# A change to a kernel

A Trainium2 kernel in Tile for eight cores. Each change is traced through the code before it is run; then its result is given, and at the end why.

## The reference

~~~python
import numpy as np
import jax
import jax.numpy as jnp
def _softmax(x, axis=-1):
    return jax.nn.softmax(x, axis=axis)
def _gelu(x):
    return jax.nn.gelu(x, approximate=True)
def _silu(x):
    return jax.nn.silu(x)
def _sigmoid(x):
    return jax.nn.sigmoid(x)
def _layernorm(x, axis=-1, eps=1e-05):
    m = jnp.mean(x, axis=axis, keepdims=True)
    v = jnp.var(x, axis=axis, keepdims=True)
    return (x - m) / jnp.sqrt(v + eps)
def _scatter_add(tgt, idx, src, axis=0):
    return tgt.at[idx].add(src)
def _segment_sum(src, seg, n):
    return jax.ops.segment_sum(src, seg, n)
kernel_name = 'mk_sandwich_d1_jaxref_r8_28b76e'
def setup_float32(seed: int=0):
    np.random.seed(seed)
    _w = jnp.asarray
    def _L0_attn_setup():
        import jax, jax.numpy as jnp
        import numpy as np
        N_HEAD = 32
        ROPE_BASE = 10000.0
        def _rope_cos_sin(T, n_elem, dtype):
            theta = 1.0 / ROPE_BASE ** (jnp.arange(0, n_elem, 2, dtype=dtype) / n_elem)
            seq_idx = jnp.arange(T, dtype=dtype)
            idx_theta = jnp.outer(seq_idx, theta)
            idx_theta2 = jnp.concatenate([idx_theta, idx_theta], axis=-1)
            return (jnp.cos(idx_theta2), jnp.sin(idx_theta2))
        def _apply_rope(x, cos, sin):
            d2 = x.shape[-1] // 2
            rot = jnp.concatenate([-x[..., d2:], x[..., :d2]], axis=-1)
            return x * cos + rot * sin
        key = jax.random.key(0)
        k1, k2, k3, k4 = jax.random.split(key, 4)
        B, T, C = (1, 256, 512)
        s_in = 1.0 / np.sqrt(C)
        return {'x': jax.random.normal(k1, (B, T, C), jnp.float32), 'w_attn': jax.random.normal(k2, (3 * C, C), jnp.float32) * s_in, 'w_proj': jax.random.normal(k3, (C, C), jnp.float32) * s_in, 'adapter_wte': jax.random.normal(k4, (10, C), jnp.float32), 'gating': jnp.ones((1,), jnp.float32)}
    _L0_attn_in = _L0_attn_setup()
    def _L0_ffn_setup():
        import jax, jax.numpy as jnp
        import numpy as np
        D = 512
        F = 1376
        B, S = (4, 256)
        key = jax.random.key(0)
        k_x, k_g, k_u, k_d = jax.random.split(key, 4)
        scale = 0.02
        return {'x': jax.random.normal(k_x, (B, S, D), dtype=jnp.float32), 'W_gate': jax.random.normal(k_g, (F, D), dtype=jnp.float32) * scale, 'W_up': jax.random.normal(k_u, (F, D), dtype=jnp.float32) * scale, 'W_down': jax.random.normal(k_d, (D, F), dtype=jnp.float32) * scale}
    _L0_ffn_in = _L0_ffn_setup()
    _d = {'L0_attn_x': _L0_attn_in['x'], 'L0_attn_w_attn': _L0_attn_in['w_attn'], 'L0_attn_w_proj': _L0_attn_in['w_proj'], 'L0_attn_adapter_wte': _L0_attn_in['adapter_wte'], 'L0_attn_gating': _L0_attn_in['gating'], 'L0_ffn_W_gate': _L0_ffn_in['W_gate'], 'L0_ffn_W_up': _L0_ffn_in['W_up'], 'L0_ffn_W_down': _L0_ffn_in['W_down']}
    _x0 = _d['L0_attn_x']
    _d['L0_attn_x'] = jax.random.normal(jax.random.fold_in(jax.random.key(0), 1), (2, 1024, 512), dtype=_x0.dtype)
    del _x0
    return _d
def reference_float32(L0_attn_x, L0_attn_w_attn, L0_attn_w_proj, L0_attn_adapter_wte, L0_attn_gating, L0_ffn_W_gate, L0_ffn_W_up, L0_ffn_W_down):
    def _L0_attn_ref(x, w_attn, w_proj, adapter_wte, gating):
        import jax, jax.numpy as jnp
        import numpy as np
        N_HEAD = 32
        ROPE_BASE = 10000.0
        def _rope_cos_sin(T, n_elem, dtype):
            theta = 1.0 / ROPE_BASE ** (jnp.arange(0, n_elem, 2, dtype=dtype) / n_elem)
            seq_idx = jnp.arange(T, dtype=dtype)
            idx_theta = jnp.outer(seq_idx, theta)
            idx_theta2 = jnp.concatenate([idx_theta, idx_theta], axis=-1)
            return (jnp.cos(idx_theta2), jnp.sin(idx_theta2))
        def _apply_rope(x, cos, sin):
            d2 = x.shape[-1] // 2
            rot = jnp.concatenate([-x[..., d2:], x[..., :d2]], axis=-1)
            return x * cos + rot * sin
        B, T, C = x.shape
        H = N_HEAD
        hd = C // H
        qkv = jnp.einsum('btc,oc->bto', x, w_attn)
        q, k, v = jnp.split(qkv, 3, axis=-1)
        q = q.reshape(B, T, H, hd).transpose(0, 2, 1, 3)
        k = k.reshape(B, T, H, hd).transpose(0, 2, 1, 3)
        v = v.reshape(B, T, H, hd).transpose(0, 2, 1, 3)
        cos, sin = _rope_cos_sin(T, hd, x.dtype)
        q = _apply_rope(q, cos, sin)
        k = _apply_rope(k, cos, sin)
        scores = jnp.einsum('bhqd,bhkd->bhqk', q, k) / jnp.sqrt(jnp.asarray(hd, x.dtype))
        causal = jnp.tril(jnp.ones((T, T), bool))
        scores = jnp.where(causal, scores, jnp.asarray(-jnp.inf, x.dtype))
        attn = jax.nn.softmax(scores, axis=-1)
        y = jnp.einsum('bhqk,bhkd->bhqd', attn, v)
        aT = adapter_wte.shape[0]
        prefix = adapter_wte[None]
        aqkv = jnp.einsum('btc,oc->bto', prefix, w_attn)
        _, ak, av = jnp.split(aqkv, 3, axis=-1)
        ak = ak.reshape(1, aT, H, hd).transpose(0, 2, 1, 3)
        av = av.reshape(1, aT, H, hd).transpose(0, 2, 1, 3)
        ascores = jnp.einsum('bhqd,xhkd->bhqk', q, ak) / jnp.sqrt(jnp.asarray(C, x.dtype))
        ascores = gating[0] * jax.nn.softmax(ascores.astype(jnp.float32), axis=-1).astype(q.dtype)
        y = y + jnp.einsum('bhqk,xhkd->bhqd', ascores, av)
        y = y.transpose(0, 2, 1, 3).reshape(B, T, C)
        return jnp.einsum('btc,oc->bto', y, w_proj)
    def _L0_ffn_ref(x, W_gate, W_up, W_down):
        import jax, jax.numpy as jnp
        import numpy as np
        D = 512
        F = 1376
        B, S = (4, 256)
        out_shape = x.shape[:-1] + (W_down.shape[0],)
        xt = x.reshape(-1, x.shape[-1])
        up = xt @ W_up.T
        gate = jax.nn.silu(xt @ W_gate.T)
        y = gate * up @ W_down.T
        return y.reshape(out_shape)
    x = L0_attn_x
    x = x + _layernorm(_L0_attn_ref(_layernorm(x, axis=-1), L0_attn_w_attn, L0_attn_w_proj, L0_attn_adapter_wte, L0_attn_gating), axis=-1)
    x = x + _layernorm(_L0_ffn_ref(_layernorm(x, axis=-1), L0_ffn_W_gate, L0_ffn_W_up, L0_ffn_W_down), axis=-1)
    return x
_drawn_inputs = setup_float32
def setup_float32(seed=0):
    import zlib
    import numpy as np
    out = dict(_drawn_inputs(seed))
    spreads = {}
    factors = {}
    for name, (base, spread) in spreads.items():
        noise = np.random.default_rng([zlib.crc32(name.encode()), seed]).standard_normal(out[name].shape)
        drawn = base * np.exp(spread * noise) if base else spread * noise
        out[name] = jnp.asarray(drawn.astype(out[name].dtype))
    for name, factor in factors.items():
        out[name] = (out[name] * factor).astype(out[name].dtype)
    return out
def setup_inputs():
    return {k: jnp.asarray(v).astype(jnp.bfloat16) for k, v in setup_float32(0).items()}
def reference(**inputs):
    out = reference_float32(**{k: v.astype(jnp.float32) for k, v in inputs.items()})
    return jax.tree.map(lambda v: v.astype(jnp.bfloat16), out)
~~~

## The kernel

This version passes the check below.

~~~python
from contextlib import ExitStack
import numpy as np
import ml_dtypes
import concourse.bass as bass
from concourse import mybir
BF = mybir.dt.bfloat16
F32 = mybir.dt.float32
ACTF = mybir.ActivationFunctionType
ALU = mybir.AluOpType
AX = mybir.AxisListType
T = 1024
C = 512
HD = 16
NH = 8
AT = 10
FH = 688
EXCH = [(0, 512), (512, 512)]
GQ = 256
def input_shard_spec():
    return {
        "L0_attn_w_proj": (("core_a", "core_b", "hbm"), None),
        "L0_ffn_W_gate": ("core_a", ("core_b", "hbm")),
        "L0_ffn_W_up": ("core_a", ("core_b", "hbm")),
        "L0_ffn_W_down": (("core_a", "core_b", "hbm"), None),
    }
def _constants():
    bf = ml_dtypes.bfloat16
    theta = 1.0 / 10000.0 ** (np.arange(0, HD, 2, dtype=np.float32) / HD)
    ang = np.outer(np.arange(T, dtype=np.float32), theta)
    ang = np.concatenate([ang, ang], axis=1).T
    cos = np.tile(np.cos(ang), (NH, 1)).astype(bf)
    sin = np.tile(np.sin(ang), (NH, 1)).astype(bf)
    rot = np.zeros((128, 128), np.float32)
    for h in range(NH):
        for d in range(8):
            rot[h * HD + d + 8, h * HD + d] = -1.0
            rot[h * HD + d, h * HD + d + 8] = 1.0
    p = np.arange(128)
    pos = p // HD
    head = 4 * (pos // 2 % 2) + 2 * (pos // 4) + pos % 2
    small = np.zeros((128, 32), np.float32)
    for m in range(4):
        small[:, 24 + m] = pos % 4 == m
    for h in range(NH):
        small[:, 8 + h] = head == h
        small[:80, 16 + h] = p[:80] // AT == h
    small[:, 2] = 1e-5
    small[:, 3] = -0.5
    sq = np.concatenate([np.eye(128), rot], axis=1).astype(bf)
    return np.concatenate([cos, sin], axis=1), sq, small
def kernel(tc, ins, outs):
    nc = tc.nc
    pid = nc.partition_id()
    batch = pid // 4
    hg = pid % 4
    trig_np, sq_np, small_np = _constants()
    trig_d = nc.inline_tensor(trig_np, name="trig")
    sq_d = nc.inline_tensor(sq_np, name="sqc")
    small_d = nc.inline_tensor(small_np, name="smallc")
    x = ins["L0_attn_x"]
    w_attn = ins["L0_attn_w_attn"]
    w_proj = ins["L0_attn_w_proj"]
    wte = ins["L0_attn_adapter_wte"]
    gating = ins["L0_attn_gating"]
    Wg = ins["L0_ffn_W_gate"]
    Wu = ins["L0_ffn_W_up"]
    Wd = ins["L0_ffn_W_down"]
    out = outs[0]
    groups = [list(range(8))]
    V, G, A, PE = nc.vector, nc.gpsimd, nc.scalar, nc.tensor
    ET = mybir.EngineType
    st = ExitStack()
    with st:
        cst = st.enter_context(tc.sbuf_pool(name="cst", bufs=1))
        wk = st.enter_context(tc.sbuf_pool(name="wk", bufs=2))
        pS = st.enter_context(tc.psum_pool(name="pS", bufs=2))
        pY = st.enter_context(tc.psum_pool(name="pY", bufs=1))
        pM = st.enter_context(tc.psum_pool(name="pM", bufs=3))
        st.enter_context(tc.manual_schedule(engines={ET.PE, ET.Activation, ET.DVE, ET.SP, ET.Pool}))
        def ctile(shape, dt, name):
            return cst.tile(shape, dt, name=name)
        xres = [ctile([128, C], BF, f"xres{e}") for e in range(2)]
        def load_x(e, eng):
            eng.dma_start(out=xres[e][:], in_=x[:, bass.ds(pid * 64 + 512 * e, 64), :])
        def load_w(i, eng):
            rows = w_attn[bass.ds(hg * 128 + i * C, 128), :]
            eng.dma_start(out=wat[:, i, :], in_=rows)
        sq = ctile([128, 256], BF, "sq")
        small = ctile([128, 32], F32, "small")
        wat = ctile([128, 3, C], BF, "wat")
        trig = ctile([128, 2, T], BF, "trig")
        trig_src = trig_d[:, :].rearrange("p (a t) -> p a t", a=2)
        wte8 = ctile([80, C], BF, "wte8")
        gt = ctile([80, 1], BF, "gt")
        wpn = ctile([64, C], BF, "wpn")
        wdn = ctile([64, 2 * FH], BF, "wdn")
        wdl = ctile([64, 96], BF, "wdl")
        wgu = ctile([128, 2, 6, 128], BF, "wgu")
        load_x(0, nc.sync)
        nc.scalar.dma_start(out=sq[:], in_=sq_d[:, :])
        load_w(0, nc.scalar)
        load_x(1, nc.sync)
        load_w(1, nc.scalar)
        load_w(2, nc.sync)
        nc.gpsimd.dma_start(out=small[:], in_=small_d[:, :])
        nc.scalar.dma_start(out=trig[:, :, 0:512], in_=trig_src[:, :, 0:512])
        nc.sync.dma_start(out=wpn[:], in_=w_proj[:, :])
        nc.sync.dma_start(out=wdn[:], in_=Wd[:, :])
        nc.sync.dma_start(out=wdl[:].rearrange("p (a f) -> p a f", a=2),
                          in_=Wd[:, :].rearrange("p (a f) -> p a f", a=2)[:, :, 640:688])
        for i, w in enumerate((Wg, Wu)):
            nc.sync.dma_start(out=wgu[:, i, 0:5, :], in_=w[0:640, :].rearrange("(t p) c -> p t c", p=128))
            nc.sync.dma_start(out=wgu[0:48, i, 5, :], in_=w[640:688, :])
        nc.sync.dma_start(out=trig[:, :, 512:T], in_=trig_src[:, :, 512:T])
        nc.gpsimd.dma_start(out=wte8[:], in_=wte[None, :, :].broadcast_to([NH, AT, C]))
        nc.gpsimd.dma_start(out=gt[:], in_=gating[None, :].broadcast_to([80, 1]))
        xTr = [ctile([128, 8, 4, 64], BF, f"xTr{e}") for e in range(2)]
        wpdall = ctile([128, 8, 15, 64], BF, "wpdall")
        wgall = ctile([128, 8, 2, FH], BF, "wgall")
        rcs = [ctile([128, 8, nq // 8], BF, f"rc{e}") for e, (q0, nq) in enumerate(EXCH)]
        oalls = [ctile([nq // 4, 8, C], BF, f"oall{e}") for e, (q0, nq) in enumerate(EXCH)]
        shared = [t[:] for t in xTr + [wpdall, wgall] + rcs + oalls]
        cx = st.enter_context(tc.collective(replica_groups=groups, shared_outs=shared, sems=len(shared)))
        sems = dict(zip([ap.tensor.name for ap in shared], cx.sems))
        incs = {}
        def send(dst, dst_ap, src, **pattern):
            k = dst[:].tensor.name
            incs[k] = cx.remote_dma_broadcast_einops(dst_ap, src, remote_sem=sems[k], **pattern)
        def arrive(dst):
            k = dst[:].tensor.name
            cx.wait_inc(sems[k], incs[k], acquire=[dst[:]])
        A2A = dict(rearrange="R p (S t) -> S p R t")
        AG = dict(repeat="R p f -> S p R f")
        ident = sq[:, 0:128]
        rotT = sq[:, 128:256]
        mhalf = small[:, 3:4]
        wm = ctile([128, 256], BF, "wm")
        V.memset(wm[:], 0.0)
        zero = ctile([128, 128], BF, "zero")
        G.memset(zero[:], 0.0)
        va = ctile([128, 8, NH, 32], BF, "va")
        G.memset(va[:], 1.0)
        wpd = ctile([128, 15, 64], BF, "wpd")
        V.memset(wpd[96:128, 14, :], 0.0)
        junk = ctile([128, 8], BF, "junk")
        A.activation(junk[:], wm[:, 0:8], ACTF.Exp)
        ps = pM.tile([128, 256], F32, name="ps_warm", tag="m")
        for i in range(20):
            PE.matmul(ps[:], wm[:, 0:128], wm[:], start=True, stop=True)
        def warm(k, n=256):
            ps = pM.tile([128, 256], F32, name="ps_warm", tag="m")
            for i in range(k):
                PE.matmul(ps[:, 0:n], wm[:, 0:128], wm[:, 0:n], start=True, stop=True)
        def rstd_of(rs, var, n, p=128):
            V.tensor_scalar(rs, var, 1e-5, None, ALU.add)
            G.tensor_tensor(rs, rs, mhalf[0:p, :].broadcast_to([p, n]), ALU.pow)
        waT = ctile([128, 3, 4, 128], BF, "waT")
        def attn_weight(i):
            ps = pM.tile([128, 4, 128], BF, name="ps_wa", tag="m")
            for cc in range(4):
                o = ps[:, cc, :]
                if i < 2:
                    o = o.rearrange("p (r h e) -> p h r e", r=2, h=2)
                PE.transpose(o, wat[:, i, cc * 128:(cc + 1) * 128], ident)
            A.copy(waT[:, i, :, :], ps[:])
        xTs = [ctile([128, 2, 4, 4, 64], BF, f"xTs{e}") for e in range(2)]
        qk = ctile([128, 2, T], BF, "qk")
        kT = ctile([128, 4, T], BF, "kT")
        def stat_rows(src, n):
            s6 = wk.tile([128, 6], F32, name="s6", bufs=4)
            mv = wk.tile([128, 2], F32, name="mvt", bufs=4)
            rs = wk.tile([128, 1], F32, name="rst", bufs=4)
            V.bn_stats(s6[0:n, :], src)
            V.bn_aggr(mv[0:n, :], s6[0:n, :])
            rstd_of(rs[0:n, :], mv[0:n, 1:2], 1, n)
            return mv, rs
        def tokens(e, mv, rs):
            xn = wk.tile([128, C], BF, name="xn")
            V.tensor_scalar(xn[:], xres[e][:], mv[:, 0:1], rs[:], ALU.subtract, ALU.mult)
            for b in range(2):
                ps = pM.tile([128, 4, 64], BF, name="ps_xt", tag="m")
                for cc in range(4):
                    PE.transpose(ps[:, cc, :], xn[64 * b:64 * b + 64, cc * 128:(cc + 1) * 128],
                                 ident[64 * b:64 * b + 64, 64 * b:64 * b + 64])
                (A.copy if b else V.tensor_copy)(
                    xTs[e][:, b, :, :, :], ps[:, None, :, :].broadcast_to([128, 4, 4, 64]))
            send(xTr[e], xTr[e][:].rearrange("p r a t -> p r (a t)"), xTs[e][:].rearrange("p b s a t -> p (b s a t)"),
                 **A2A)
        def quarter(qt, act=False):
            copy = A.copy if act else V.tensor_copy
            xr, r0 = xTr[qt // 2], 4 * (qt % 2)
            sl = slice(qt * 256, qt * 256 + 256)
            ps = pM.tile([128, 2, 256], F32, name="ps_qk", tag="m")
            for i in range(2):
                for cc in range(4):
                    PE.matmul(ps[:, i, :], waT[:, i, cc, :], xr[:, r0:r0 + 4, cc, :], start=cc == 0, stop=cc == 3)
            yield
            raw = wk.tile([128, 2, 256], BF, name="raw")
            copy(raw[:], ps[:])
            t1 = wk.tile([128, 2, 256], BF, name="t1")
            t2 = wk.tile([128, 2, 256], BF, name="t2")
            V.tensor_tensor(t1[:], raw[:], trig[:, 0:1, sl].broadcast_to([128, 2, 256]), ALU.mult)
            yield
            ps = pM.tile([128, 2, 256], F32, name="ps_rot", tag="m")
            PE.matmul(ps[:].rearrange("p i t -> p (i t)"), rotT, raw[:].rearrange("p i t -> p (i t)"), start=True,
                      stop=True)
            yield
            V.tensor_tensor(t2[:], ps[:], trig[:, 1:2, sl].broadcast_to([128, 2, 256]), ALU.mult)
            V.tensor_tensor(qk[:, :, sl], t1[:], t2[:], ALU.add)
            for m in range(4):
                V.tensor_scalar(kT[:, m, sl], qk[:, 1, sl], small[:, 24 + m:25 + m], None, ALU.mult)
            yield
            ps = pM.tile([128, 2, NH, HD], F32, name="ps_v", tag="m")
            for t in range(2):
                for cc in range(4):
                    for b in range(2):
                        PE.matmul(ps[64 * b:64 * b + 64, t, :, :], xr[:, r0 + 2 * t + b, cc, :], waT[:, 2, cc, :],
                                  start=cc == 0, stop=cc == 3)
            yield
            copy(va[:, qt * 2:qt * 2 + 2, :, 0:HD], ps[:])
            yield
        akb = ctile([128, NH, AT], BF, "akb")
        avb = ctile([80, NH, 32], BF, "avb")
        def adapter():
            wteT = ctile([128, 4, 80], BF, "wteT")
            ps = pM.tile([128, 4, 80], BF, name="ps_wte", tag="m")
            for cc in range(4):
                PE.transpose(ps[:, cc, :], wte8[:, cc * 128:(cc + 1) * 128], ident[0:80, 0:80])
            A.copy(wteT[:], ps[:])
            hmg = ctile([80, NH], F32, "hmg")
            V.tensor_scalar(hmg[:], small[0:80, 16:24], gt[:], None, ALU.mult)
            G.memset(avb[:], 0.0)
            V.tensor_copy(avb[:, :, HD], small[0:80, 16:24])
            ps = pM.tile([128, 512], F32, name="ps_ak", tag="m")
            for cc in range(4):
                PE.matmul(ps[:, 0:AT], waT[:, 1, cc, :], wteT[:, cc, 0:AT], start=cc == 0, stop=cc == 3)
            V.tensor_tensor(akb[:], ps[:, None, 0:AT].broadcast_to([128, NH, AT]),
                            small[:, 8:16].unsqueeze(2).broadcast_to([128, NH, AT]), ALU.mult)
            ps = pM.tile([128, 512], F32, name="ps_av", tag="m")
            for cc in range(4):
                PE.matmul(ps[0:80, 0:128], wteT[:, cc, :], waT[:, 2, cc, :], start=cc == 0, stop=cc == 3)
            V.tensor_tensor(avb[:, :, 0:HD], ps[0:80, 0:128].rearrange("p (h d) -> p h d", h=NH),
                            hmg[:].unsqueeze(2).broadcast_to([80, NH, HD]), ALU.mult)
        wgT = ctile([128, 2, FH], BF, "wgT")
        wgl = ctile([128, 4, 2, 2, 48], BF, "wgl")
        def chunk_in(c):
            if c < 10:
                f0 = (c // 5) * FH + (c % 5) * 128
                return wdn[:, f0:f0 + 128]
            return wdl[:]
        def wpd_part():
            ps = pM.tile([128, 16, 64], BF, name="ps_wpd", tag="m")
            for cc in range(4):
                PE.transpose(ps[:, cc, :], wpn[:, cc * 128:(cc + 1) * 128], ident[0:64, 0:64])
            for c in range(11):
                np_ = 128 if c < 10 else 96
                PE.transpose(ps[0:np_, 4 + c, :], chunk_in(c), ident[0:64, 0:64])
            V.tensor_copy(wpd[:, 0:14, :], ps[:, 0:14, :])
            V.tensor_copy(wpd[0:96, 14, :], ps[0:96, 14, :])
            send(wpdall, wpdall[:].rearrange("p r a b -> p r (a b)"), wpd[:].rearrange("p a b -> p (a b)"), **AG)
        def wgu_part():
            for i in range(2):
                ps = pM.tile([128, FH], BF, name="ps_wg", tag="m")
                for c in range(6):
                    k = 128 if c < 5 else 48
                    PE.transpose(ps[:, c * 128:c * 128 + k], wgu[0:k, i, c, :], ident[0:k, 0:k])
                (A.copy if i else V.tensor_copy)(wgT[:, i, :], ps[:])
                yield
            send(wgall, wgall[:].rearrange("p r a b -> p r (a b)"), wgT[:].rearrange("p a b -> p (a b)"), **AG)
            yield
        def ffn_arrive():
            arrive(wpdall)
            arrive(wgall)
            G.tensor_copy(wgl[:].rearrange("p g u b f -> p (g u) b f"),
                          wgall[:, :, :, 640:688].rearrange("p (b g) u f -> p (g u) b f", b=2))
        yTs = [ctile([128, nq], BF, f"yT{e}") for e, (q0, nq) in enumerate(EXCH)]
        ycur = {}
        def width(g, j):
            return GQ if j <= 2 * g else 128
        def scores(g, j, hf):
            n = width(g, j)
            qs = g * GQ + GQ - n
            s = pS.tile([128, 2, 2, 256], F32, name="s")
            for eo in range(2):
                for r in range(2):
                    rr = 64 * r
                    PE.matmul(s[:, r, eo, 0:n], kT[rr:rr + 64, 2 * hf + eo, j * 128:(j + 1) * 128],
                              qk[rr:rr + 64, 0, qs:qs + n], start=eo == 0, stop=True, skip_group_check=True)
            return s
        def expo(g, j, hf, s):
            n = width(g, j)
            pt = wk.tile([128, 4, 256], BF, name="pt", bufs=6)
            A.activation(pt[:, :, 0:n], s[:, :, :, 0:n].rearrange("p a b n -> p (a b) n"), ACTF.Exp, scale=0.25)
            if j >= 2 * g:
                d = pt[:, :, 0:128]
                G.affine_select(d, d, pattern=[[0, 4], [1, 128]], compare_op=ALU.is_ge, fill=0.0, base=0,
                                channel_multiplier=-1)
            return pt
        def adapter_part(g):
            sa = pM.tile([128, 512], F32, name="sa", tag="m")
            PE.matmul(sa[0:80, 0:GQ], akb[:], qk[:, 0, g * GQ:g * GQ + GQ], start=True, stop=True)
            pa = wk.tile([80, GQ], BF, name="pa")
            A.activation(pa[:], sa[0:80, 0:GQ], ACTF.Exp, scale=float(1.0 / np.sqrt(C)))
            yield
            ya = pM.tile([128, 2, GQ], F32, name="ya", tag="m")
            for hf in range(2):
                for r in range(4):
                    PE.matmul(ya[32 * r:32 * r + 32, hf, :], avb[:, 4 * hf + r, :], pa[:], start=hf == 0, stop=True,
                              skip_group_check=True)
            yield
            V.tensor_copy(yraw[g][:, 1, :, :], ya[:])
            yield
        def av(g, j, hf, pt):
            n = width(g, j)
            if j == 0 and hf == 0:
                ycur[g] = pY.tile([128, 2, GQ], F32, name="y")
            y = ycur[g]
            for r in range(4):
                PE.matmul(y[32 * r:32 * r + 32, hf, GQ - n:GQ], va[:, j, 4 * hf + r, :], pt[:, r, 0:n],
                          start=j == 0 and hf == 0, stop=True, skip_group_check=True)
        yraw = {}
        def finish_y(g):
            q0 = g * GQ
            raw = yraw.pop(g)
            yp = pM.tile([128, 32, 32], BF, name="yp", tag="m")
            for u in range(2):
                for a in range(2):
                    for eo in range(2):
                        k = 4 * (4 * u + 2 * a + eo)
                        PE.transpose(yp[:, k:k + 4, :].rearrange("p r d -> p (r d)"),
                                     raw[:, a, eo, u * 128:u * 128 + 128], ident)
            rd = wk.tile([128, 32], F32, name="rd")
            yn = wk.tile([128, 2, 2, 8, HD], BF, name="yn")
            V.reciprocal(rd[:], yp[:, :, HD])
            V.tensor_tensor(yn[:].rearrange("p u a h d -> p (u a h) d"), yp[:, :, 0:HD],
                            rd[:].unsqueeze(2).broadcast_to([128, 32, HD]), ALU.mult)
            yy = wk.tile([128, 2, 8, HD], BF, name="yy")
            V.tensor_tensor(yy[:], yn[:, :, 0, :, :], yn[:, :, 1, :, :], ALU.add)
            yield
            ps = pM.tile([128, 2, 128], BF, name="ps_yt", tag="m")
            for u in range(2):
                PE.transpose(ps[:, u, :], yy[:, u, :, :].rearrange("p h d -> p (h d)"), ident)
            for e, (e0, nq) in enumerate(EXCH):
                if e0 <= q0 < e0 + nq:
                    V.tensor_copy(yTs[e][:, q0 - e0:q0 - e0 + GQ], ps[:].rearrange("p u n -> p (u n)"))
                    if q0 + GQ == e0 + nq:
                        send(rcs[e], rcs[e][:], yTs[e][:], **A2A)
                        tails.append(layer_tail(e))
            yield
        def layer_tail(e):
            q0, nq = EXCH[e]
            t = nq // 8
            n = 2 * t
            fin = e == 1
            if not fin:
                yield
                yield
                ffn_arrive()
            arrive(rcs[e])
            rc = rcs[e]
            ps = pM.tile([128, 512], F32, name="ps_pr", tag="m")
            for cc in range(4):
                for b in range(2):
                    PE.matmul(ps[b * t:(b + 1) * t, :], rc[:, 4 * b + cc, :], wpdall[:, :, cc, :],
                              start=cc == 0, stop=cc == 3)
            mv, rs = stat_rows(ps[0:n, :], n)
            yield
            x1 = wk.tile([128, C], F32, name="x1")
            V.scalar_tensor_tensor(x1[:], ps[:], rs[:], xres[e][:], ALU.mult, ALU.add)
            shift = wk.tile([128, 1], F32, name="shift")
            V.tensor_tensor(shift[:], mv[:, 0:1], rs[:], ALU.mult)
            mv, rs = stat_rows(x1[0:n, :], n)
            yield
            x1s = wk.tile([128, C], F32, name="x1s")
            G.tensor_tensor(x1s[:], x1[:], shift[:].broadcast_to([128, C]), ALU.subtract)
            yield
            xm = wk.tile([128, C], BF, name="xm")
            V.tensor_scalar(xm[0:n, :], x1[0:n, :], mv[0:n, 0:1], rs[0:n, :], ALU.subtract, ALU.mult)
            yield
            ps = pM.tile([128, 4, 128], BF, name="ps_xt2", tag="m")
            for cc in range(4):
                PE.transpose(ps[:, cc, 0:n], xm[0:n, cc * 128:(cc + 1) * 128], ident[0:n, 0:n])
            x2T = wk.tile([128, 4, 128], BF, name="x2T")
            V.tensor_copy(x2T[:, :, 0:n], ps[:, :, 0:n])
            yield
            hT = wk.tile([128, 11, 128], BF, name="hT")
            def gate_up(c0, ps, gus=(0, 1)):
                ncn = min(2, 11 - c0)
                np_ = 128 if c0 < 10 else 96
                for gu in gus:
                    for ci in range(ncn):
                        c = c0 + ci
                        for cc in range(4):
                            if c < 10:
                                f0 = (c % 5) * 128
                                lhs = wgall[:, cc + 4 * (c // 5), gu, f0:f0 + 128]
                            else:
                                lhs = wgl[:, cc, gu, :, :].rearrange("p b f -> p (b f)")
                            PE.matmul(ps[0:np_, gu, ci, 0:n], lhs, x2T[:, cc, 0:n], start=cc == 0, stop=cc == 3)
            def silu(c0, ps):
                ncn = min(2, 11 - c0)
                np_ = 128 if c0 < 10 else 96
                sg = wk.tile([128, 2, 128], F32, name="sg")
                A.activation(sg[0:np_, 0:ncn, 0:n], ps[0:np_, 0, 0:ncn, 0:n], ACTF.Silu)
                V.tensor_tensor(hT[0:np_, c0:c0 + ncn, 0:n], sg[0:np_, 0:ncn, 0:n], ps[0:np_, 1, 0:ncn, 0:n], ALU.mult)
            def silu_act(c0, ps):
                ncn = min(2, 11 - c0)
                np_ = 128 if c0 < 10 else 96
                th = wk.tile([128, 2, 128], BF, name="th")
                A.activation(th[0:np_, 0:ncn, 0:n], ps[0:np_, 0, 0:ncn, 0:n], ACTF.Tanh, scale=0.5)
                return th
            def silu_dve(c0, ps, th):
                ncn = min(2, 11 - c0)
                np_ = 128 if c0 < 10 else 96
                sg = wk.tile([128, 2, 128], F32, name="sg")
                V.scalar_tensor_tensor(sg[0:np_, 0:ncn, 0:n], th[0:np_, 0:ncn, 0:n], 1.0, ps[0:np_, 0, 0:ncn, 0:n],
                                       ALU.add, ALU.mult)
                V.scalar_tensor_tensor(hT[0:np_, c0:c0 + ncn, 0:n], sg[0:np_, 0:ncn, 0:n], 0.5,
                                       ps[0:np_, 1, 0:ncn, 0:n], ALU.mult, ALU.mult)
            def down(c0, ps):
                for c in range(c0, min(11, c0 + 2)):
                    np_ = 128 if c < 10 else 96
                    PE.matmul(ps[0:n, :], hT[0:np_, c, 0:n], wpdall[0:np_, :, 4 + c, :], start=c == 0, stop=c == 10)
            def gu_tile():
                return pM.tile([128, 2, 2, 128], F32, name="ps_gu", tag="m")
            if fin:
                pd = pY.tile([128, 512], F32, name="y")
                for c0 in range(0, 14, 2):
                    if c0 < 11:
                        pg = gu_tile()
                        gate_up(c0, pg)
                        silu(c0, pg)
                    if c0 >= 4:
                        down(c0 - 4, pd)
                down(10, pd)
                ps = pd
            else:
                old = None
                for c0 in range(0, 11, 2):
                    pg = gu_tile()
                    gate_up(c0, pg, (0,))
                    if old:
                        silu_dve(*old)
                    yield
                    gate_up(c0, pg, (1,))
                    old = (c0, pg, silu_act(c0, pg))
                    yield
                silu_dve(*old)
                yield
                ps = pM.tile([128, 512], F32, name="ps_dn", tag="m")
                for c0 in range(0, 11, 2):
                    down(c0, ps)
                    yield
            mv, rs = stat_rows(ps[0:n, :], n)
            yield
            fn = wk.tile([128, C], F32, name="fn")
            V.tensor_scalar(fn[0:n, :], ps[0:n, :], mv[0:n, 0:1], rs[0:n, :], ALU.subtract, ALU.mult)
            ot = ctile([n, C], BF, f"ot{e}")
            V.tensor_tensor(ot[:], fn[0:n, :], x1s[0:n, :], ALU.add)
            oall = oalls[e]
            send(oall, oall[:], ot[:], **AG)
            yield
            yield
            arrive(oall)
            for b in range(2):
                nc.sync.dma_start(out=out[b, q0:q0 + nq, :].rearrange("(s i) c -> i s c", s=8),
                                  in_=oall[b * t:(b + 1) * t, :, :])
            yield
        mv0, rs0 = stat_rows(xres[0][:], 128)
        attn_weight(0)
        mv1, rs1 = stat_rows(xres[1][:], 128)
        warm(6)
        tokens(0, mv0, rs0)
        attn_weight(1)
        warm(4)
        tokens(1, mv1, rs1)
        attn_weight(2)
        wpd_part()
        warm(7)
        arrive(xTr[0])
        for _ in quarter(0, True):
            pass
        chunks = [(g, j, hf) for g in range(4) for j in range(2 * g + 2) for hf in range(2)]
        first = {g: chunks.index((g, 0, 0)) for g in range(4)}
        last = {g: max(i for i, c in enumerate(chunks) if c[0] == g) for g in range(4)}
        ready = {0}
        def rest():
            yield from quarter(1)
            ready.add(1)
            arrive(xTr[1])
            yield from wgu_part()
            for qt in range(2, 4):
                yield from quarter(qt)
                ready.add(qt)
        adq, fins, tails, base = [], [], [], [rest()]
        def step(q):
            while q:
                try:
                    next(q[0])
                    return True
                except StopIteration:
                    q.pop(0)
            return False
        def begin(g):
            yraw[g] = wk.tile([128, 2, 2, GQ], BF, name="yraw")
            adq.append(adapter_part(g))
        def ahead(i):
            if i >= len(chunks):
                return
            g = chunks[i][0]
            if i == first[g] and g:
                while g not in ready:
                    step(base)
                begin(g)
            ss[i] = scores(*chunks[i])
        def late(k):
            if k < 0:
                return
            g, j, hf = chunks[k]
            av(g, j, hf, pts.pop(k))
            if k == last[g]:
                V.tensor_copy(yraw[g][:, 0, :, :], ycur.pop(g)[:])
                fins.append(finish_y(g))
        ss, pts = {}, {}
        ahead(0)
        pts[0] = expo(*chunks[0], ss.pop(0))
        adapter()
        begin(0)
        for i in range(0, len(chunks) + 2, 2):
            ahead(i + 1)
            if i and i < len(chunks):
                pts[i] = expo(*chunks[i], ss.pop(i))
            late(i - 2)
            late(i - 1)
            if i + 1 < len(chunks):
                ahead(i + 2)
                pts[i + 1] = expo(*chunks[i + 1], ss.pop(i + 1))
            if ycur:
                y = list(ycur.values())[0]
                PE.matmul(y[:, 0, :], zero[:], wm[:], start=False, stop=True, skip_group_check=True)
            step(adq)
            step(fins)
            step(tails)
            if not (step(base) and step(base)):
                step(tails)
        while step(fins) or step(tails):
            pass
~~~

## The check

Each version is built for the chip and then run in the instruction-level simulator with its race detector on. The run must end, and the outputs must be finite and agree with the reference within bounds. A version can fail by a data race, a semaphore race, a deadlock, NaN or inf, wrong values, a read of memory that it has not written, or a refusal by the build. The simulator fills memory that was never written with NaN and refuses most reads of bytes that still belong to an earlier tile. Tile gives a tile its slot at its first write; tiles of one tag take their slots in the order in which the code first writes them, while other ready work may be reordered; a deadlock over slots is found when the kernel is built.

## Change 1, to the kernel above

~~~diff
--- before.py
+++ after.py
@@ -336,7 +336,7 @@
                             rd[:].unsqueeze(2).broadcast_to([128, 32, HD]), ALU.mult)
             yy = wk.tile([128, 2, 8, HD], BF, name="yy")
             V.tensor_tensor(yy[:], yn[:, :, 0, :, :], yn[:, :, 1, :, :], ALU.add)
-            yield
+            yield 1
             ps = pM.tile([128, 2, 128], BF, name="ps_yt", tag="m")
             for u in range(2):
                 PE.transpose(ps[:, u, :], yy[:, u, :, :].rearrange("p h d -> p (h d)"), ident)
@@ -353,8 +353,7 @@
             n = 2 * t
             fin = e == 1
             if not fin:
-                yield
-                yield
+                yield 2
                 ffn_arrive()
             arrive(rcs[e])
             rc = rcs[e]
@@ -364,25 +363,24 @@
                     PE.matmul(ps[b * t:(b + 1) * t, :], rc[:, 4 * b + cc, :], wpdall[:, :, cc, :],
                               start=cc == 0, stop=cc == 3)
             mv, rs = stat_rows(ps[0:n, :], n)
-            yield
+            yield 1
             x1 = wk.tile([128, C], F32, name="x1")
             V.scalar_tensor_tensor(x1[:], ps[:], rs[:], xres[e][:], ALU.mult, ALU.add)
             shift = wk.tile([128, 1], F32, name="shift")
             V.tensor_tensor(shift[:], mv[:, 0:1], rs[:], ALU.mult)
             mv, rs = stat_rows(x1[0:n, :], n)
-            yield
+            yield 1
             x1s = wk.tile([128, C], F32, name="x1s")
             G.tensor_tensor(x1s[:], x1[:], shift[:].broadcast_to([128, C]), ALU.subtract)
-            yield
             xm = wk.tile([128, C], BF, name="xm")
             V.tensor_scalar(xm[0:n, :], x1[0:n, :], mv[0:n, 0:1], rs[0:n, :], ALU.subtract, ALU.mult)
-            yield
+            yield 1
             ps = pM.tile([128, 4, 128], BF, name="ps_xt2", tag="m")
             for cc in range(4):
                 PE.transpose(ps[:, cc, 0:n], xm[0:n, cc * 128:(cc + 1) * 128], ident[0:n, 0:n])
             x2T = wk.tile([128, 4, 128], BF, name="x2T")
             V.tensor_copy(x2T[:, :, 0:n], ps[:, :, 0:n])
-            yield
+            yield 1
             hT = wk.tile([128, 11, 128], BF, name="hT")
             def gate_up(c0, ps, gus=(0, 1)):
                 ncn = min(2, 11 - c0)
@@ -459,8 +457,7 @@
             V.tensor_tensor(ot[:], fn[0:n, :], x1s[0:n, :], ALU.add)
             oall = oalls[e]
             send(oall, oall[:], ot[:], **AG)
-            yield
-            yield
+            yield 3
             arrive(oall)
             for b in range(2):
                 nc.sync.dma_start(out=out[b, q0:q0 + nq, :].rearrange("(s i) c -> i s c", s=8),
@@ -476,30 +473,38 @@
         tokens(1, mv1, rs1)
         attn_weight(2)
         wpd_part()
-        warm(7)
+        adapter()
+        warm(2)
         arrive(xTr[0])
-        for _ in quarter(0, True):
-            pass
+        q01 = [quarter(0, True), quarter(1, True)]
+        for i in range(5):
+            for q in q01:
+                next(q)
+        wgp = wgu_part()
+        next(wgp)
+        next(wgp)
+        next(wgp)
         chunks = [(g, j, hf) for g in range(4) for j in range(2 * g + 2) for hf in range(2)]
         first = {g: chunks.index((g, 0, 0)) for g in range(4)}
         last = {g: max(i for i, c in enumerate(chunks) if c[0] == g) for g in range(4)}
-        ready = {0}
+        ready = {0, 1}
         def rest():
-            yield from quarter(1)
-            ready.add(1)
             arrive(xTr[1])
-            yield from wgu_part()
             for qt in range(2, 4):
                 yield from quarter(qt)
                 ready.add(qt)
         adq, fins, tails, base = [], [], [], [rest()]
+        now = [0]
+        held = {}
         def step(q):
             while q:
+                if held.get(id(q[0]), 0) > now[0]:
+                    return False
                 try:
-                    next(q[0])
+                    held[id(q[0])] = now[0] + (next(q[0]) or 0)
                     return True
                 except StopIteration:
-                    q.pop(0)
+                    held.pop(id(q.pop(0)), None)
             return False
         def begin(g):
             yraw[g] = wk.tile([128, 2, 2, GQ], BF, name="yraw")
@@ -524,7 +529,6 @@
         ss, pts = {}, {}
         ahead(0)
         pts[0] = expo(*chunks[0], ss.pop(0))
-        adapter()
         begin(0)
         for i in range(0, len(chunks) + 2, 2):
             ahead(i + 1)
@@ -543,5 +547,8 @@
             step(tails)
             if not (step(base) and step(base)):
                 step(tails)
-        while step(fins) or step(tails):
-            pass
+            now[0] += 1
+        while fins or tails:
+            now[0] += 4
+            if not step(fins):
+                step(tails)
~~~

### Trace

1. The diff, hunk by hunk.
 - `finish_y`: the middle `yield` becomes `yield 1`; Python scheduling only, with `ps_yt` (tag "m") allocated after it.
 - `layer_tail` start: two yields become `yield 2` before `ffn_arrive()` (semaphores of `wpdall`, `wgall`).
 - `layer_tail` middle: yields become `yield 1`, and the one between `x1s` and `xm` goes; wk tiles and `ps_xt2`.
 - `layer_tail` end: two yields become `yield 3` before `arrive(oall)`.
 - Prologue: `adapter()` moves ahead of `arrive(xTr[0])`; `warm(7)` becomes `warm(2)`; `quarter(0, True)` run to exhaustion becomes five rounds over `q01`; three `next(wgp)` calls; `ready` starts as `{0, 1}`; `rest()` loses quarter 1 and `wgu_part`; `step` gains `held` and `now`.
 - The old `adapter()` call is removed.
 - Loop end: `now[0] += 1`, and a new drain loop.

2. Yields in `finish_y` and the tails. A yielded number k sets `held[id] = now + k`, and `step` returns False while that exceeds `now`. Does a False strand a generator? `now` rises by 1 per trip and by 4 per drain trip, while the largest hold is 3, so each drain trip finds the hold expired. When `fins` is exhausted, `step` pops it and returns False, so `tails` runs. `held.pop(id(q.pop(0)), None)` clears the entry while the object is still alive, so a recycled id carries no stale hold. The drain ends with both lists empty.

3. The removed yield between `x1s` and `xm`. `xm` reads `x1`, `mv` and `rs`, and `x1s` reads `x1` and `shift`; all were written in earlier segments, and neither reads the other. The GpSimd and VectorE operations both only read `x1`. Nothing changes except which work sits between them.

4. `adapter()` before `arrive(xTr[0])`. It reads `waT[:, 1]` and `waT[:, 2]`, filled by `attn_weight(1)` and `attn_weight(2)` above it; `wte8`, `gt` and `small`, whose DMAs are issued near the start; and `ident`. It writes `akb` and `avb`, and it reads no `xTr`. Its PSUM tiles `ps_wte`, `ps_ak` and `ps_av` are each consumed before it returns. The operands exist before first use, so the move is sound.

5. `wgp`: `wgu_part` yields after i=0, after i=1 and after the `send`. The three `next(wgp)` calls run both copies and the `send` of `wgall`, so `incs["wgall"...]` exists before `ffn_arrive`. The count of three is exact.

6. The `q01` loop: `for i in range(5): for q in q01: next(q)`. Segments of `quarter`, by its yields:
 - segment 1: the `ps_qk` matmuls, yield;
 - segment 2: `copy(raw[:], ps[:])` and `t1`, yield;
 - segment 3: the `ps_rot` matmul, yield;
 - segment 4: `t2`, `qk`, four `kT`, yield;
 - segment 5: the `ps_v` matmuls, yield;
 - segment 6: `copy(va[:, qt * 2:qt * 2 + 2, :, 0:HD], ps[:])`, yield.

 The first trip i=0 runs segment 1 of quarters 0 and 1. The middle trip i=2 runs segment 3 of both. The last trip i=4 runs segment 5 of both, stopping at the yield after the V matmuls. Segment 6 needs a sixth `next`.

7. Does anything else advance those two generators? `q01` and its members occur only in that loop. `rest()` now starts at `arrive(xTr[1])` and creates `quarter(2)` and `quarter(3)` only. The old `yield from quarter(1)` and the old exhausting `for _ in quarter(0, True)` are both deleted. `ready = {0, 1}` tells `ahead` that both quarters are complete, so no step is taken on their account. A suspended generator never runs its remaining body. The copy into `va` for qt=0 (blocks 0, 1) and for qt=1 (blocks 2, 3) is therefore never emitted.

8. Is `va[:, 0:4, :, 0:HD]` then unwritten? No: `G.memset(va[:], 1.0)` fills the whole tile, so columns 0:16 of blocks 0 to 3 hold 1.0. The read is of initialised, finite bytes owned by `va`, so neither NaN nor a refused read follows.

9. What the attention does with it. `av` multiplies `va[:, j, 4*hf + r, :]` with `pt`.
 - First chunks, g=0, j=0 and 1: every V column is 1.0, so each numerator equals the denominator in column HD, and after `V.reciprocal` the causal part is exactly about 1.0 in all 16 dims.
 - Middle, g=1, j=0..3: all four blocks are ones, so the result is again 1.0.
 - Last, g=3, j=0..7: blocks 0 to 3 contribute ones and blocks 4 to 7 true V, copied by quarters 2 and 3, which run to the end under `yield from`.

 For tokens 0 to 511 of each batch the causal attention output is a constant 1 rather than a softmax-weighted V; later tokens mix in ones. The adapter half stays right, but the projection is then layer-normalised to unit scale and added to `xres`, so the error is of order one.

10. Could something earlier stop the run? pM has three slots. The interleaved order on tag "m" is qk0, qk1, rot0, rot1, v0, v1. rot0 takes the third slot. rot1 takes qk0's slot, freed by the `raw` copy of trip 1. v0 and v1 take slots freed by `raw` of quarter 1 and `t2` of quarter 0. The two `ps_v` tiles have no reader, so their release depends only on their matmuls, and the following `ps_wg` tiles, written by PE too, find slots. `raw`, `t1` and `t2` have bufs=2 for two live quarters. No cycle appears.

11. Slots later in the loop. Base holds twelve quarter segments instead of twenty-one, so it is done earlier relative to tail 0, which starts after chunk 11. At a new `ps_gu` the live "m" tiles are at most the old `ps_gu` and a `ya` whose copy is two adapter segments away, two of three slots. `while g not in ready: step(base)` always advances, because base yields None and is never held. `ready.add(2)` and `ready.add(3)` are still reached.

12. Weighing. The scheduling changes, the moved adapter and the `wgall` send close. The five-trip loop over six-segment generators omits both V copies on every schedule, and the memset to 1.0 makes the result finite. The forecast is a completed run whose outputs disagree with the reference.

Verdict before the run: it gives wrong values (chance of passing: 3 in 100).

### Result

The version gave wrong values.

~~~text
AssertionError: relative error 7.829718e-01 > 2e-2
assert 0.7829717920474033 < 0.02
~~~

## Trying a fix

Steps 6 and 7 of the trace found this fault: `for i in range(5)` leaves both `q01` generators before segment 6, so `va` blocks 0 to 3 keep the memset's 1.0. The relative error 0.783 against the bound 0.02 fits that constant V. A sixth round supplies both copies.

~~~diff
--- before.py
+++ after.py
@@ -478,5 +478,5 @@
         arrive(xTr[0])
         q01 = [quarter(0, True), quarter(1, True)]
-        for i in range(5):
+        for i in range(6):
             for q in q01:
                 next(q)
~~~

Six calls of `next` end each `quarter` at its last yield, after the `va` copy, and raise no StopIteration. Both `ps_v` tiles gain their reader before the first `ps_wg` takes a third slot of tag "m"; the second `ps_wg` waits for the copy of v0, which is already emitted. The remaining risk is a slot cycle or a second numerical fault in the new hold schedule; the walk over holds, `ready` and the drain shows neither, so passing is likely. Chance of passing: 93 in 100.

The patched version passed the check.

The pass confirms that six rounds give values within the bound; the patched version was not run on a chip. The patch cures the fault: both `va` copies are emitted again. It gives up none of the change, keeping the interleaved quarters, the holds, the early `adapter()` and the early `wgall` send. No run tested those hunks one by one. The three `next(wgp)` calls match `wgu_part` and need no mending.

## Why change 1 failed

A Python generator runs only as far as its next `yield`; this is a rule of the language, and whatever stands after the last stop adds no instruction to the kernel. Before the change, `for _ in quarter(0, True)` and `yield from quarter(1)` ran to exhaustion, whatever the number of segments. A chip would be harmed too: the instructions are absent from the program, so it would compute the same wrong attention.

The trace in hindsight. The forecast was right, by the right cause; steps 6 to 9 decided it.

Step 11 is false in "twelve quarter segments instead of twenty-one": the old `rest()` had eighteen quarter segments, the other three being from `wgu_part`. It is also false in "two adapter segments away": `adapter_part` writes `ya` in its second segment and copies it in the next one, so the copy is one segment away; the count of two live slots stands. Step 2 is false in "while the object is still alive": in `held.pop(id(q.pop(0)), None)` the popped generator's last reference goes once `id` returns. No generator is created before `held.pop` acts, so the conclusion stands.

The patched version's pass supports the closings of steps 2, 4, 5 and 11 on holds, the moved `adapter()`, the early `send` and slots, since it keeps all of those lines.

To carry over. When a loop that exhausts a generator is replaced by a fixed number of `next` calls, count the yields that the generator reaches, one inside a loop once for each trip (`wgu_part` has two `yield` statements and stops three times), and check that the last piece of work lies before the last call's stop. Look also for an earlier fill, such as a memset to 1.0, that would turn a skipped write into finite wrong values.
